# A change to a kernel

A Trainium2 kernel in raw Bass. Each change is traced through the code before it is run; then its result is given, and at the end why.

## The inputs

The reference program's inputs, by name, type and shape:

~~~text
L0_attn_hidden_states: float32 [1, 2048, 512]
L0_attn_w_qkv: float32 [1536, 512]
L0_attn_b_qkv: float32 [1536]
L0_ffn_gate_w: float32 [16, 512]
L0_ffn_sgate_w: float32 [1, 512]
L0_ffn_w13: float32 [16, 704, 512]
L0_ffn_w2: float32 [16, 512, 352]
L0_ffn_shared_gate_up_w: float32 [2816, 512]
L0_ffn_shared_down_w: float32 [512, 1408]
L0_c: float32 [1, 512]
L0_wmod: float32 [512, 3072]
~~~

## The kernel

This version passes the check below. Parts that the changes do not touch are left out, as marked.

~~~python
import numpy as np
import concourse.bass as bass
from concourse import mybir
from concourse.alu_op_type import AluOpType as ALU
from contextlib import ExitStack
F32 = mybir.dt.float32
F32R = mybir.dt.float32r
BF16 = mybir.dt.bfloat16
I32 = mybir.dt.int32
U32 = mybir.dt.uint32
ACT = mybir.ActivationFunctionType
X = mybir.AxisListType.X
P = 128
TOKENS = 2048
DIM = 512
HEADS = 16
HEAD = DIM // HEADS
KC = DIM // P
TT = TOKENS // P
EXPERTS = 16
TOP = 4
INNER = 352
# ... lines 23 to 25 left out
def staged(eng, n, stages, period=2, peeled=0):
    leads = [lead for _, lead in stages]
    start, end = peeled - min(leads), n - max(leads)
    end -= (end - start) % period
    def step(s):
        for stage, lead in stages:
            if 0 <= s + lead < n:
                stage(s + lead, (s + lead) % period)
    for s in range(-max(leads), start):
        step(s)
    with eng.Fori(0, (end - start) // period) as i:
        for u in range(period):
            for stage, lead in stages:
                stage(period * i + (start + u + lead), (start + u + lead) % period)
    for s in range(end, n - min(leads)):
        step(s)
def settle(eng, settled):
    eng.sem_inc(settled, 1)
def tile_of(ap, t):
    if isinstance(t, int):
        return ap[:, t]
    return ap[:, bass.ds(t, 1)].squeeze(1)
def rows_of(dram, t, rows=P):
    return dram[bass.ds(t * rows, rows), :]
def norm_and_project(nc, persist, x, w_qkv_t, b_qkv, rope, c, w_mod_t):
    ctx = ExitStack()
    with ctx:
        def sb(name, shape, dt=F32):
            return ctx.enter_context(nc.sbuf_tensor(name, shape, dt))
        def sem(name):
            return ctx.enter_context(nc.semaphore(name))
# ... lines 57 to 79 left out
        ident = persist.ident
        R, V = persist.R, persist.V
# ... lines 82 to 114 left out
        const_step = sem("const_step")
# ... lines 116 to 119 left out
        block = ctx.enter_context(nc.Block())
        @block.sync
        def _(sync):
# ... lines 123 to 149 left out
        def _(pool):
# ... lines 151 to 163 left out
            for part in range(2):
                nc.gpsimd.affine_select(out=own_tile[:], in_=own_tile[:], compare_op=ALU.not_equal, fill=1.0,
                                        base=-TT * part, pattern=[[-1, TT]],
                                        channel_multiplier=1).then_inc(const_step, 1)
# ... lines 168 to 184 left out
        def _(act):
# ... lines 186 to 207 left out
        def _(vec):
# ... lines 209 to 220 left out
            base = 3
# ... lines 222 to 280 left out
        def _(pe):
# ... lines 282 to 364 left out
def merged(prepare, attend):
# ... lines 366 to 369 left out
    total, work = sum(cost(k, e) for k, e in prepare), sum(share(k, e) for k, e in attend)
    out, left, spent, done = [], list(prepare), 0.0, 0.0
    for kind, e in attend:
# ... lines 373 to 381 left out
    for kind, e in events:
        out.append((kind, dict(e, use=use, turned=turned.get((e["hh"], e["g"])) if kind == "M" else 0)))
# ... lines 384 to 387 left out
def attention(nc, persist):
    prepare, M_UNITS = prepare_events()
    first, BLOCKS = attend_events(first=True)
    first, _ = numbered(merged(prepare, first))
    both, STEP_USES = numbered(merged(prepare, attend_events()[0]))
    last, _ = numbered(attend_events(last=True)[0])
    prepare, FIRST_USES = numbered(prepare)
    SLICES = TT // SLICE
    CREDITS = 2
    ctx = ExitStack()
    with ctx:
        def sb(name, shape, dt=F32):
            return ctx.enter_context(nc.sbuf_tensor(name, shape, dt))
        def psum(name, shape):
            return ctx.enter_context(nc.psum_tensor(name, shape, F32))
        def sem(name):
            return ctx.enter_context(nc.semaphore(name))
        R, V, ident = persist.R, persist.V, persist.ident
# ... lines 406 to 419 left out
        ps_x = psum("ps_x", [P, DIM])
# ... lines 421 to 435 left out
        block = ctx.enter_context(nc.Block())
# ... lines 437 to 470 left out
        def _(pool):
            def handle(eng, kind, q, u, e, ahead):
                if kind == "T" and e["g"] == TT // SLICE - 1 and e["kind"] == 1:
                    eng.wait_ge(x_ready, ahead + 1)
                    if e["hh"] == 0:
                        nc.gpsimd.tensor_copy(v_pair[u][:], V[:, :, bass.ds(q * 2, 2), :]).then_inc(v_ready, 1)
                    if not isinstance(q, int) or q < PAIRS - 1:
                        build(nc.gpsimd, q + 1, e["hh"])
            for i in range(2):
                for j in range(2):
                    nc.gpsimd.memset(kT[i][j][STACK:P, :].bitcast(F32), 1.0).then_inc(rows_set, 1)
            pool.wait_ge(rows_set, 4)
            pool.wait_ge(stack_ready, BUILD)
            build(nc.gpsimd, 0, 1)
            walk(handle)(pool)
        @block.scalar
        def _(act):
            def handle(eng, kind, q, u, e, ahead):
                if kind == "T":
                    g = e["g"]
                    dst = (kT, qT)[e["kind"]][u][e["hh"]][0:STACK, g * DIM:(g + 1) * DIM]
                    eng.wait_ge(x_ready, ahead + 1)
                    nc.scalar.activation(dst, ps_x[0:STACK, :], ACT.Copy).then_inc(x_taken, 1)
                elif kind == "S":
                    b, n = e["b"] % 2, q * BLOCKS + e["b"]
                    eng.wait_ge(s_ready, n + 1)
                    eng.wait_ge(p_used, n + 1)
                    nc.scalar.activation(probs[b][:, :, e["skip"]:], ps_s[b][:, :, e["skip"]:], ACT.Exp,
                                         scale=HEAD ** -0.5).then_inc(p_ready, 1)
                elif kind == "E":
                    eng.wait_ge(p_used, q * BLOCKS + (e["blocks"] + CREDITS))
                    eng.wait_ge(x_ready, ahead)
                    nc.scalar.activation(o_sb[:, 0], ps_o[0:HEAD + 1, :], ACT.Copy).then_inc(o_taken, 1)
            walk(handle)(act)
        @block.vector
        def _(vec):
# ... lines 507 to 546 left out
        def _(pe):
# ... lines 548 to 550 left out
            def handle(eng, kind, q, u, e, ahead):
# ... lines 552 to 602 left out
                elif kind == "O":
                    eng.wait_ge(o_taken, (q * SLICES + (e["s"] + 1)) * 2)
                    settle(eng, persist.settled)
                    for j in range(SLICE):
                        for hh in range(2):
                            at = (j * 2 + hh) * (HEAD + 1)
# ... lines 609 to 612 left out
SLOTS = 2 * P
SLOT_TILES = (TOKENS * TOP - EXPERTS) // SLOTS + EXPERTS
MOST = TOKENS // SLOTS
LOGITS = EXPERTS + 1
def norm_and_route(nc, persist, x, gates_t):
    ctx = ExitStack()
    with ctx:
        def sb(name, shape, dt=F32):
            return ctx.enter_context(nc.sbuf_tensor(name, shape, dt))
        def sem(name):
            return ctx.enter_context(nc.semaphore(name))
        R, ident = persist.R, persist.ident
        h2T_hi, h2T_lo = persist.wide_hi, persist.wide_lo
# ... lines 626 to 630 left out
        x1 = sb("x1", [P, 2, DIM])
# ... lines 632 to 647 left out
        picked = sb("picked", [P, TT, TOP, EXPERTS])
# ... lines 649 to 657 left out
        slot_number = sb("slot_number", [P, TT, TOP])
        passed = sb("passed", [P, SLOT_TILES, EXPERTS])
        tile_number = sb("tile_number", [P, SLOT_TILES])
        expert_iota = sb("expert_iota", [P, EXPERTS])
        full_iota = sb("full_iota", [P, 1, MOST])
        tile_iota = sb("tile_iota", [P, SLOT_TILES, 1])
# ... lines 664 to 670 stand in the diff
        ps_pos = ctx.enter_context(nc.psum_tensor("ps_pos", [P, TT, EXPERTS], F32))
        ps_count = ctx.enter_context(nc.psum_tensor("ps_count", [P, EXPERTS, 1], F32))
# ... lines 673 to 678 left out
        x1_stored = [sem(f"x1_stored{i}") for i in range(2)]
# ... lines 680 to 694 left out
        route_step = sem("route_step")
        member_ready = sem("member_ready")
# ... lines 697 to 702 stand in the diff
        def _(sync):
            sync.dma_start(mod[:], persist.mod_dram[:, 0:3]).then_inc(consts_loaded, 16)
            sync.dma_start(gate_raw[:], gates_t).then_inc(consts_loaded, 16)
            for u in range(2):
                sync.dma_start(x_in[:, u], rows_of(x, u)).then_inc(x_loaded[u], 16)
# ... lines 708 to 725 stand in the diff
            nc.gpsimd.iota(expert_iota[:], [[1, EXPERTS]], base=0, channel_multiplier=0,
                           allow_small_or_imprecise_dtypes=True).then_inc(const_ready, 1)
            nc.gpsimd.iota(full_iota[:], [[SLOTS, MOST]], base=0, channel_multiplier=0,
                           allow_small_or_imprecise_dtypes=True).then_inc(const_ready, 1)
# ... lines 730 to 742 stand in the diff
                nc.gpsimd.tensor_tensor(h2[:, u], h2[:, u], mod[:, 2], ALU.mult).then_inc(h2_scaled, 1)
                pool.wait_ge(h2_scaled, t + 1)
                nc.gpsimd.tensor_tensor(h2[:, u], h2[:, u], mod[:, 1], ALU.add).then_inc(h2_ready, 1)
            staged(pool, TT, [(modulate, 2)])
            pool.wait_ge(cleared, 16)
        @block.scalar
        def _(act):
            act.wait_ge(consts_loaded, 32)
            nc.scalar.activation(gate_hi[:], gate_raw[:], ACT.Copy).then_inc(gate_hi_ready, 1)
            def std(t, u):
                act.wait_ge(var_ready, t + 1)
                nc.scalar.activation(small[:, 1:2], small[:, 0:1], ACT.Sqrt).then_inc(std_ready, 1)
            def split_hi(t, u):
                act.wait_ge(h2T_summed, t + 1)
                nc.scalar.activation(h2T_hi[:, :, bass.ds(t * P, P)], ps_t[u][:].rearrange("p (k n) -> p k n", n=P),
                                     ACT.Copy).then_inc(hi_ready, 1)
            def store_h2(t, u):
                act.wait_ge(h2_ready, t + 1)
                act.dma_start(rows_of(persist.h2_dram, t), h2[:, u]).then_inc(h2_stored[u], 16)
            staged(act, TT, [(std, 2), (store_h2, 1), (split_hi, 1)])
            for n in range(TOKENS // DIM):
                act.wait_ge(logitsT_summed, n + 1)
                nc.scalar.activation(logitsT[:, n * DIM:(n + 1) * DIM], ps_l[n % 2][0:LOGITS, :],
                                     ACT.Copy).then_inc(logitsT_ready, 1)
            act.wait_ge(shifted_ready, 1)
            nc.scalar.activation(exps[:], shifted[:], ACT.Exp).then_inc(exps_ready, 1)
            nc.scalar.activation(gate_exp[:], logits[:, :, EXPERTS], ACT.Exp, scale=-1.0).then_inc(exps_ready, 1)
        @block.vector
        def _(vec):
# ... lines 772 to 774 left out
            def residual(t, u):
                vec.wait_ge(x_loaded[u], 16 * (t // 2 + 1) if isinstance(t, int) else (t - u) * 8 + 16)
                vec.wait_ge(x1_stored[u], 16 * (t // 2) if isinstance(t, int) else (t - u) * 8)
                nc.vector.tensor_tensor(x1[:, u], tile_of(R, t)[:, 0:DIM], mod[:, 0], ALU.mult).then_inc(scaled, 1)
                vec.wait_ge(scaled, t + 1)
                nc.vector.tensor_tensor(x1[:, u], x1[:, u], x_in[:, u], ALU.add).then_inc(x1_ready, 1)
                vec.wait_ge(x1_ready, t + 1)
            def normalise(t, u):
                s = t * NORM_STEPS
                nc.vector.bn_stats(stats[:], x1[:, u]).then_inc(norm_step, 1)
# ... lines 785 to 788 left out
                nc.vector.tensor_scalar(small[:, 0:1], mv[:, 1:2], EPS, None, ALU.add).then_inc(var_ready, 1)
# ... lines 790 to 792 left out
                vec.wait_ge(h2_stored[u], 16 * (t // 2) if isinstance(t, int) else (t - u) * 8)
                nc.vector.tensor_scalar(h2[:, u], x1[:, u], mv[:, 0:1], small[:, 2:3],
                                        ALU.subtract, ALU.mult).then_inc(xn_ready, 1)
# ... lines 796 to 825 left out
            each = [P, TT, TOP, EXPERTS]
# ... lines 827 to 850 left out
        def _(pe):
# ... lines 852 to 868 left out
            pe.wait_ge(logitsT_ready, TOKENS // DIM)
# ... lines 870 to 882 left out
SPANS = TOKENS // DIM
def shared_expert(nc, persist, w_shared_t):
    GU = KC * 2 * P
    ctx = ExitStack()
    with ctx:
        def sb(name, shape, dt=F32):
# ... lines 889 to 895 stand in the diff
        silu = [sb(f"sh_silu{i}", [P, DIM]) for i in range(2)]
        act_sb = [sb(f"sh_act{i}", [P, DIM]) for i in range(2)]
        a_hi = [sb(f"sh_a_hi{i}", [P, DIM], F32R) for i in range(2)]
        a_lo = [sb(f"sh_a_lo{i}", [P, DIM], F32R) for i in range(2)]
# ... lines 900 to 906 stand in the diff
        w_hi_ready = sem("sh_hi_ready")
        w_lo_ready = sem("sh_lo_ready")
# ... lines 909 to 912 left out
        a_hi_ready = sem("a_hi_ready")
        a_lo_ready = sem("a_lo_ready")
# ... lines 915 to 926 stand in the diff
                sync.wait_ge(w_hi_ready, j - 1)
                sync.wait_ge(w_lo_ready, j - 1)
                sync.dma_start(raw[u][:], w_shared_t[bass.ds(j, 1)].rearrange("o p n -> p (o n)")).then_inc(loaded[u], 16)
            with sync.Fori(0, (CHUNKS - 2) // 2) as i:
                for u in (0, 1):
                    load(2 * i + 2 + u, u)
            load(CHUNKS - 1, 0)
        @block.gpsimd
        def _(pool):
            def enter(t, u):
# ... lines 937 to 953 stand in the diff
                act.wait_ge(loaded[u], 16 * (j // 2 + 1) if isinstance(j, int) else (j - u) * 8 + 16)
                nc.scalar.activation(w_hi[u][:], raw[u][:], ACT.Copy).then_inc(w_hi_ready, 1)
            def hidden(t, u):
                v = u % 2
                if u % SPANS == 1 and not (isinstance(t, int) and t > N - SPANS):
                    j = chunk_of(t, u)
                    act.wait_ge(y_ready, (t - u % SPANS) * 4)
                    split_weights(j + 1, (u // SPANS + 1) % 2)
                act.wait_ge(gu_ready, t + 1)
                nc.scalar.activation(silu[v][:], ps_gu[v][:, 0], ACT.Silu).then_inc(silu_ready, 1)
                act.wait_ge(act_ready, t + 1)
                nc.scalar.activation(a_hi[v][:], act_sb[v][:], ACT.Copy).then_inc(a_hi_ready, 1)
            split_weights(0, 0)
# ... lines 967 to 972 stand in the diff
                vec.wait_ge(w_hi_ready, j + 1)
                nc.vector.tensor_tensor(w_lo[u][:], raw[u][:], w_hi[u][:].bitcast(F32), ALU.subtract).then_inc(w_lo_ready, 1)
            def hidden(t, u):
                v = u % 2
                vec.wait_ge(silu_ready, t + 1)
                nc.vector.tensor_tensor(act_sb[v][:], silu[v][:], ps_gu[v][:, 1], ALU.mult).then_inc(act_ready, 1)
                vec.wait_ge(a_hi_ready, t + 1)
                nc.vector.tensor_tensor(a_lo[v][:], act_sb[v][:], a_hi[v][:].bitcast(F32), ALU.subtract).then_inc(a_lo_ready, 1)
                if u % SPANS == 1 and not (isinstance(t, int) and t > N - SPANS):
                    split_weights(chunk_of(t, u) + 1, (u // SPANS + 1) % 2)
            def add(t, u):
                for c in range(4):
# ... lines 985 to 996 stand in the diff
                    pe.wait_ge(w_lo_ready, chunk_of(t, u) + 1)
                if not (isinstance(t, int) and t < 2):
                    pe.wait_ge(act_ready, t - 1)
                cols = bass.ds((u % SPANS) * DIM, DIM)
                for half in range(2):
                    for k in range(KC):
                        at = (2 * k + half) * P
# ... lines 1004 to 1007 left out
            def down(t, u):
                w, v = (u // SPANS) % 2, u % 2
                pe.wait_ge(a_lo_ready, t + 1)
                for c in range(4):
                    rows = slice(c * P, (c + 1) * P)
                    pe.wait_ge(y_added, 4 * t + (c + 1))
                    nc.tensor.matmul(ps_y[c][:], a_lo[v][:, rows], w_hi[w][:, GU:], start=True, stop=False)
                    nc.tensor.matmul(ps_y[c][:], a_hi[v][:, rows], w_lo[w][:, GU:], start=False, stop=False)
                    nc.tensor.matmul(ps_y[c][:], a_hi[v][:, rows], w_hi[w][:, GU:], start=False,
                                     stop=True).then_inc(y_ready, 1)
# ... lines 1018 to 1022 left out
def routed_experts(nc, persist, w_experts, w_tails):
    ctx = ExitStack()
    with ctx:
        def sb(name, shape, dt=F32):
            return ctx.enter_context(nc.sbuf_tensor(name, shape, dt))
        def sem(name):
            return ctx.enter_context(nc.semaphore(name))
        ident = persist.ident
        raw = [sb(f"ex_raw{i}", [P, W13 + W2]) for i in range(2)]
        flat_hi = persist.wide_hi[:].rearrange("p k n -> p (k n)")
        flat_lo = persist.wide_lo[:].rearrange("p k n -> p (k n)")
        w13_hi = [flat_hi[:, i * W13:(i + 1) * W13] for i in range(2)]
# ... lines 1035 to 1043 stand in the diff
        xT_lo = [sb(f"xT_lo{i}", [P, KC, SLOTS], F32R) for i in range(2)]
        silu = sb("ex_silu", [P, 3, SLOTS])
        hidden = sb("ex_hidden", [P, 3, SLOTS])
        a_hi = [sb(f"ex_a_hi{i}", [P, 3, SLOTS], F32R) for i in range(2)]
        a_lo = [sb(f"ex_a_lo{i}", [P, 3, SLOTS], F32R) for i in range(2)]
        y_sb = [sb(f"y_sb{i}", [P, 2, DIM]) for i in range(2)]
        ps_x = ctx.enter_context(nc.psum_tensor("ex_ps_x", [P, KC, SLOTS], F32))
        ps_gu = [ctx.enter_context(nc.psum_tensor(f"ex_ps_gu{i}", [P, 2, SLOTS], F32)) for i in range(3)]
        ps_y = ctx.enter_context(nc.psum_tensor("ex_ps_y", [P, 2, DIM], F32))
        table_loaded = sem("table_loaded")
        table_step = sem("table_step")
        table_turned = sem("table_turned")
        table_ready = sem("table_ready")
# ... lines 1057 to 1068 left out
        hidden_ready = sem("hidden_ready")
        a_hi_ready = sem("ex_a_hi_ready")
# ... lines 1071 to 1084 stand in the diff
                    sync.wait_ge(w2_lo_ready, 2 * t - 2)
                e = sync.value_load(persist.tile_expert[0:1, t:t + 1] if isinstance(t, int) else
                                    persist.tile_expert[0:1, bass.ds(t, 1)], min_val=0, max_val=EXPERTS - 1)
                sync.dma_start(raw[u][:, 0:W13 + 2 * DIM],
# ... lines 1089 to 1104 stand in the diff
                nc.gpsimd.tensor_copy(now[u][:], slot_tok[:, 2 * t:2 * t + 2] if isinstance(t, int) else
                                      slot_tok[:, bass.ds(2 * t, 2)]).then_inc(now_ready, 1)
                pool.wait_ge(now_ready, t + 1)
                settle(pool, persist.settled)
                for c in range(2):
# ... lines 1110 to 1116 stand in the diff
                act.wait_ge(x_turned, t + 1)
                nc.scalar.activation(xT_hi[u][:], ps_x[:], ACT.Copy).then_inc(x_hi_ready, 1)
            def split_w13(t, u):
                act.wait_ge(w_loaded[u], arrivals(t, u, 32))
                if not (isinstance(t, int) and t < 2):
                    act.wait_ge(gu_ready, 3 * t - 3)
                nc.scalar.activation(w13_hi[u], raw[u][:, 0:W13], ACT.Copy).then_inc(w13_hi_ready, 1)
            def split_w2(t, u):
                if not (isinstance(t, int) and t < 2):
                    act.wait_ge(y_ready, 2 * t - 2)
                nc.scalar.activation(w2_hi[u][:, 0:2 * DIM], raw[u][:, W13:W13 + 2 * DIM],
                                     ACT.Copy).then_inc(w2_hi_ready, 1)
                nc.scalar.activation(w2_hi[u][0:TAIL, 2 * DIM:], raw[u][0:TAIL, W13 + 2 * DIM:],
                                     ACT.Copy).then_inc(w2_hi_ready, 1)
            def activate(t, u):
                for m, (a, b) in enumerate(PARTS):
                    act.wait_ge(gu_ready, 3 * t + (m + 1))
                    nc.scalar.activation(silu[0:b - a, m], ps_gu[m][0:b - a, 0], ACT.Silu).then_inc(silu_ready, 1)
# ... lines 1135 to 1153 stand in the diff
            def split_w13(t, u):
                vec.wait_ge(w13_hi_ready, t + 1)
                nc.vector.tensor_tensor(w13_lo[u], raw[u][:, 0:W13], w13_hi[u].bitcast(F32),
                                        ALU.subtract).then_inc(w13_lo_ready, 1)
            def split_w2(t, u):
# ... lines 1159 to 1163 left out
            def multiply(t, u):
                vec.wait_ge(a_lo_ready, 3 * t)
                for m, (a, b) in enumerate(PARTS):
                    vec.wait_ge(silu_ready, 3 * t + (m + 1))
                    nc.vector.tensor_tensor(hidden[0:b - a, m], silu[0:b - a, m], ps_gu[m][0:b - a, 1],
                                            ALU.mult).then_inc(hidden_ready, 1)
                for m, (a, b) in enumerate(PARTS):
# ... lines 1171 to 1183 stand in the diff
                for c in range(2):
                    for k in range(KC):
                        last = nc.tensor.transpose(ps_x[:, k, c * P:(c + 1) * P], rows[u][:, c, k * P:(k + 1) * P], ident[:])
                last.then_inc(x_turned, 1)
            def up(t, u):
                pe.wait_ge(x_lo_ready, t + 1)
                pe.wait_ge(w13_lo_ready, t + 1)
                for m, (a, b) in enumerate(PARTS):
                    if not (isinstance(t, int) and t == 0):
                        pe.wait_ge(hidden_ready, 3 * t + (m - 2))
                    for half in range(2):
                        for k in range(KC):
                            at = (2 * k + half) * INNER
# ... lines 1197 to 1200 left out
            def down(t, u):
                pe.wait_ge(a_lo_ready, 3 * t + 3)
                pe.wait_ge(w2_lo_ready, 2 * t + 2)
                for c in range(2):
                    if not (isinstance(t, int) and t == 0):
                        pe.wait_ge(y_taken, 2 * t + (c - 1))
                    for m, (a, b) in enumerate(PARTS):
                        at = slice(m * DIM, (m + 1) * DIM)
                        cols = slice(c * P, (c + 1) * P)
                        for n, (h, w) in enumerate(((a_lo, w2_hi), (a_hi, w2_lo), (a_hi, w2_hi))):
                            last = nc.tensor.matmul(ps_y[:, c], h[u][0:b - a, m, cols], w[u][0:b - a, at],
# ... lines 1212 to 1300 stand in the diff
    def kept(name, shape, dt=F32):
# ... lines 1302 to 1311 stand in the diff
            return stack.enter_context(nc.sbuf_tensor(name, shape, dt))
        persist.wide_hi = sb(whole, "wide_hi", [P, KC, TOKENS], F32R)
        persist.wide_lo = sb(whole, "wide_lo", [P, KC, TOKENS], F32R)
        persist.ident = sb(whole, "ident", [P, P])
        persist.ident_bf = sb(whole, "ident_bf", [P, P], BF16)
        persist.mask = sb(whole, "mask", [P, P], BF16)
        persist.own_tile = sb(whole, "own_tile", [32, TT], BF16)
        persist.top_weight = sb(whole, "top_weight", [P, TT, 8])
        persist.slots = sb(whole, "slots", [P, TT, TOP], I32)
        persist.token_id = sb(whole, "token_id", [P, TT], I32)
        persist.shared_gate = sb(whole, "shared_gate", [P, TT])
        persist.tile_expert = sb(whole, "tile_expert", [P, SLOT_TILES], I32)
        with ExitStack() as attending:
            persist.R = sb(attending, "R", [P, TT, 2 * DIM])
            with ExitStack() as values:
                persist.V = sb(values, "V", [P, TT, HEADS, HEAD + 1])
# ... lines 1328 to 1337 stand in the diff
    cos, sin = np.cos(angle), np.sin(angle)
    table = np.stack([np.concatenate([cos, cos], 1), np.concatenate([-sin, sin], 1)], 1)
    return np.ascontiguousarray(table.reshape(TT, P, 2, HEAD).transpose(1, 0, 2, 3).astype(np.float32))
def chunked(w):
    return np.ascontiguousarray(w.T.reshape(-1, P, w.shape[0]).transpose(1, 0, 2))
# ... lines 1343 to 1363 left out
def kernel(**inputs):
# ... lines 1365 to 1368 left out
    arrays, args = {}, []
    for name in _INS:
# ... lines 1371 to 1377 stand in the diff
~~~

## The check

Each version is built for the chip and then run in the instruction-level simulator with its race detector on. The run must end, and the outputs must be finite and agree with the reference within bounds. A version can fail by a data race, a semaphore race, a deadlock, NaN or inf, wrong values, a read of memory that it has not written, or a refusal by the build. The simulator fills memory that was never written with NaN and refuses most reads of bytes that still belong to an earlier tile.

## Change 1, to the kernel above

~~~diff
--- before.py
+++ after.py
@@ -664,7 +664,8 @@
         before = sb("before", [P, EXPERTS, EXPERTS])
         earlier_tok = sb("earlier_tok", [P, P], BF16)
         ones_bf = sb("ones_bf", [P, P], BF16)
-        no_token = sb("no_token", [P, SLOT_TILES * 2], I32)
+        empty_slot = sb("empty_slot", [SLOT_TILES, SLOTS, 2], I32)
+        zeros = sb("zeros", [P, DIM])
         ps_t = [ctx.enter_context(nc.psum_tensor(f"ps_h{i}", [P, DIM], F32)) for i in range(2)]
         ps_l = [ctx.enter_context(nc.psum_tensor(f"ps_l{i}", [P, DIM], F32)) for i in range(2)]
         ps_g = ctx.enter_context(nc.psum_tensor("ps_g", [P, TT, LOGITS], F32))
@@ -697,6 +698,8 @@
         counted = sem("counted")
         const_step = sem("const2_step")
         const_ready = sem("const2_ready")
+        zeros_ready = sem("zeros_ready")
+        rows_cleared = sem("rows_cleared")
         cleared = sem("cleared")
         block = ctx.enter_context(nc.Block())
         @block.sync
@@ -708,18 +711,23 @@
             with sync.Fori(0, TT // 2 - 1) as i:
                 for u in (0, 1):
                     sync.wait_ge(x1_ready, 2 * i + u + 1)
-                    sync.dma_start(rows_of(persist.x1_dram, 2 * i + u), x1[:, u]).then_inc(x1_stored[u], 16)
+                    sync.dma_start(rows_of(persist.out, 2 * i + u), x1[:, u]).then_inc(x1_stored[u], 16)
                     sync.dma_start(x_in[:, u], rows_of(x, 2 * i + u + 2)).then_inc(x_loaded[u], 16)
             for u in range(2):
                 sync.wait_ge(x1_ready, TT - 2 + u + 1)
-                sync.dma_start(rows_of(persist.x1_dram, TT - 2 + u), x1[:, u]).then_inc(x1_stored[u], 16)
-            sync.wait_ge(const_ready, 1)
+                sync.dma_start(rows_of(persist.out, TT - 2 + u), x1[:, u]).then_inc(x1_stored[u], 16)
+            sync.wait_ge(zeros_ready, 1)
+            for rows in (persist.out, persist.h2_dram):
+                for c in range(SLOTS // P):
+                    sync.dma_start(rows_of(rows, TT + c), zeros[:]).then_inc(rows_cleared, 16)
+            sync.wait_ge(rows_cleared, 32 * (SLOTS // P))
             for u in range(2):
                 sync.wait_ge(x1_stored[u], 16 * (TT // 2))
                 sync.wait_ge(h2_stored[u], 16 * (TT // 2))
         @block.gpsimd
         def _(pool):
-            nc.gpsimd.memset(no_token[:].bitcast(F32), 0.0).then_inc(const_ready, 1)
+            nc.gpsimd.memset(zeros[:], 0.0).then_inc(zeros_ready, 1)
+            nc.gpsimd.memset(empty_slot[:].bitcast(F32), 0.0).then_inc(const_step, 1)
             nc.gpsimd.memset(before[:], 1.0).then_inc(const_step, 1)
             nc.gpsimd.memset(earlier_tok[:], 1.0).then_inc(const_step, 1)
             nc.gpsimd.memset(ones_bf[:], 1.0).then_inc(const_ready, 1)
@@ -730,13 +738,14 @@
             nc.gpsimd.iota(tile_iota[:], [[1, SLOT_TILES]], base=0, channel_multiplier=0,
                            allow_small_or_imprecise_dtypes=True).then_inc(const_ready, 1)
             nc.gpsimd.iota(persist.token_id[:], [[P, TT]], base=0, channel_multiplier=1).then_inc(const_ready, 1)
-            pool.wait_ge(const_step, 2)
+            pool.wait_ge(const_step, 3)
+            nc.gpsimd.iota(empty_slot[:, :, 0], [[1, SLOTS]], base=TOKENS, channel_multiplier=0).then_inc(const_ready, 1)
             nc.gpsimd.affine_select(out=before[:], in_=before[:], compare_op=ALU.is_gt, fill=0.0, base=0,
                                     pattern=[[1, EXPERTS], [-1, EXPERTS]], channel_multiplier=0).then_inc(const_ready, 1)
             nc.gpsimd.affine_select(out=earlier_tok[:], in_=earlier_tok[:], compare_op=ALU.is_gt, fill=0.0, base=0,
                                     pattern=[[1, P]], channel_multiplier=-1).then_inc(const_ready, 1)
             pool.wait_ge(const_ready, 8)
-            pool.dma_start(persist.slot_token.rearrange("(p c) o -> p (c o)", p=P), no_token[:]).then_inc(cleared, 16)
+            pool.dma_start(persist.slot_table.rearrange("(c p) o -> c p o", p=SLOTS), empty_slot[:]).then_inc(cleared, 16)
             pool.wait_ge(consts_loaded, 32)
             def modulate(t, u):
                 pool.wait_ge(xn_ready, t + 1)
@@ -889,7 +898,7 @@
             return ctx.enter_context(nc.sbuf_tensor(name, shape, dt))
         def sem(name):
             return ctx.enter_context(nc.semaphore(name))
-        h2T_hi, h2T_lo, total = persist.wide_hi, persist.wide_lo, persist.shared_sum
+        h2T_hi, h2T_lo, total = persist.wide_hi, persist.wide_lo, sb("shared_sum", [P, TT, DIM])
         raw = [sb(f"sh_raw{i}", [P, GU + DIM]) for i in range(2)]
         w_hi = [sb(f"sh_hi{i}", [P, GU + DIM], F32R) for i in range(2)]
         w_lo = [sb(f"sh_lo{i}", [P, GU + DIM], F32R) for i in range(2)]
@@ -900,7 +909,10 @@
         ps_gu = [ctx.enter_context(nc.psum_tensor(f"ps_gu{i}", [P, 2, DIM], F32)) for i in range(2)]
         ps_y = [ctx.enter_context(nc.psum_tensor(f"ps_y{i}", [P, DIM], F32)) for i in range(4)]
         put_slot = [sb(f"put_slot{i}", [P, TOP], I32) for i in range(2)]
-        put_token = [sb(f"put_token{i}", [P, 1], I32) for i in range(2)]
+        entry = [sb(f"entry{i}", [P, TOP, 2], I32) for i in range(2)]
+        gate_loaded = sem("gate_b_loaded")
+        share_ready = sem("share_ready")
+        share_added = sem("share_added")
         put_copied = sem("put_copied")
         put = [sem(f"put{i}") for i in range(2)]
         loaded = [sem(f"sh_loaded{i}") for i in range(2)]
@@ -915,12 +927,14 @@
         y_ready = sem("y_ready")
         y_added = sem("y_added")
         block = ctx.enter_context(nc.Block())
+        CREDITS = 4
         N = CHUNKS * SPANS
         PERIOD = 2 * SPANS
         def chunk_of(t, u):
             return t // SPANS if isinstance(t, int) else (t - u % SPANS) // SPANS
         @block.sync
         def _(sync):
+            sync.dma_start(persist.gate_b[:], persist.mod_dram[:, 3]).then_inc(gate_loaded, 16)
             for j in range(2):
                 sync.dma_start(raw[j][:], w_shared_t[j]).then_inc(loaded[j], 16)
             def load(j, u):
@@ -937,17 +951,23 @@
                 if not (isinstance(t, int) and t < 2):
                     pool.wait_ge(put[u], 16 * TOP * (t // 2) if isinstance(t, int) else (t - u) * (8 * TOP))
                 nc.gpsimd.tensor_copy(put_slot[u][:], tile_of(persist.slots, t)).then_inc(put_copied, 1)
-                nc.gpsimd.tensor_copy(put_token[u][:], persist.token_id[:, t:t + 1] if isinstance(t, int) else
-                                      persist.token_id[:, bass.ds(t, 1)]).then_inc(put_copied, 1)
-                pool.wait_ge(put_copied, 2 * t + 2)
+                number = persist.token_id[:, t:t + 1] if isinstance(t, int) else persist.token_id[:, bass.ds(t, 1)]
+                nc.gpsimd.tensor_copy(entry[u][:, :, 0], number.to_broadcast([P, TOP])).then_inc(put_copied, 1)
+                nc.gpsimd.tensor_copy(entry[u][:].bitcast(F32)[:, :, 1],
+                                      tile_of(persist.top_weight, t)[:, 0:TOP]).then_inc(put_copied, 1)
+                pool.wait_ge(put_copied, 3 * t + 3)
                 settle(pool, persist.settled)
                 for j in range(TOP):
-                    pool.indirect_dma_start(persist.slot_token,
+                    pool.indirect_dma_start(persist.slot_table,
                                             bass.IndirectOffsetOnAxis(ap=put_slot[u][:, j:j + 1], axis=0),
-                                            put_token[u][:], None).then_inc(put[u], 16)
+                                            entry[u][:, j], None).then_inc(put[u], 16)
             staged(pool, TT, [(enter, 0)], peeled=2)
             for u in range(2):
                 pool.wait_ge(put[u], 16 * TOP * (TT // 2))
+            for c in range(TT):
+                pool.wait_ge(share_ready, c + 1)
+                pool.dma_start(rows_of(persist.out, c), total[:, c], accum_op=ALU.add).then_inc(share_added, 16)
+            pool.wait_ge(share_added, 16 * TT)
         @block.scalar
         def _(act):
             def split_weights(j, u):
@@ -967,6 +987,7 @@
             staged(act, N, [(hidden, 0)], PERIOD)
         @block.vector
         def _(vec):
+            vec.wait_ge(gate_loaded, 16)
             nc.vector.memset(total[:], 0.0).then_inc(zeroed, 1)
             vec.wait_ge(zeroed, 1)
             def split_weights(j, u):
@@ -985,12 +1006,18 @@
                     vec.wait_ge(y_ready, 4 * t + (c + 1))
                     row = total[:, (u % SPANS) * 4 + c]
                     nc.vector.tensor_tensor(row, row, ps_y[c][:], ALU.add).then_inc(y_added, 1)
+                if isinstance(t, int) and t >= N - SPANS:
+                    vec.wait_ge(y_added, CREDITS + 4 * t + 4)
+                    for c in range(4):
+                        n = (t % SPANS) * 4 + c
+                        nc.vector.scalar_tensor_tensor(total[:, n], total[:, n], persist.shared_gate[:, n:n + 1],
+                                                       persist.gate_b[:], ALU.mult, ALU.mult).then_inc(share_ready, 1)
             split_weights(0, 0)
             staged(vec, N, [(hidden, 0), (add, -1)], PERIOD)
         @block.tensor
         def _(pe):
             pe.wait_ge(zeroed, 1)
-            pe.sem_inc(y_added, 4)
+            pe.sem_inc(y_added, CREDITS)
             def up(t, u):
                 w, v = (u // SPANS) % 2, u % 2
                 if u % SPANS == 0:
@@ -1035,9 +1062,11 @@
         w13_lo = [flat_lo[:, i * W13:(i + 1) * W13] for i in range(2)]
         w2_hi = [sb(f"w2_hi{i}", [P, W2], F32R) for i in range(2)]
         w2_lo = [sb(f"w2_lo{i}", [P, W2], F32R) for i in range(2)]
-        slot_rows = sb("slot_rows", [2 * SLOT_TILES, P], I32)
-        slot_rows_f = sb("slot_rows_f", [2 * SLOT_TILES, P])
+        slot_rows = sb("slot_rows", [2 * SLOT_TILES, P, 2], I32)
+        slot_rows_f = sb("slot_rows_f", [2 * SLOT_TILES, 2, P])
         slot_tok = sb("slot_tok", [P, 2 * SLOT_TILES], I32)
+        slot_weight = sb("slot_weight", [P, 2 * SLOT_TILES])
+        dest = [sb(f"dest{i}", [P, 2], I32) for i in range(2)]
         now = [sb(f"now{i}", [P, 2], I32) for i in range(2)]
         rows = [sb(f"rows{i}", [P, 2, DIM]) for i in range(2)]
         xT_hi = [sb(f"xT_hi{i}", [P, KC, SLOTS], F32R) for i in range(2)]
@@ -1071,14 +1100,15 @@
         a_lo_ready = sem("ex_a_lo_ready")
         y_ready = sem("ex_y_ready")
         y_taken = sem("y_taken")
-        y_stored = [sem(f"y_stored{i}") for i in range(2)]
+        dest_ready = sem("dest_ready")
+        added = [sem(f"added{i}") for i in range(2)]
         block = ctx.enter_context(nc.Block())
         N = SLOT_TILES
         def arrivals(t, u, each=16):
             return each * (t // 2 + 1) if isinstance(t, int) else (t - u) * (each // 2) + each
         @block.sync
         def _(sync):
-            sync.dma_start(slot_rows[:], persist.slot_token.rearrange("(c p) o -> c (p o)", p=P)).then_inc(table_loaded, 16)
+            sync.dma_start(slot_rows[:], persist.slot_table.rearrange("(c p) o -> c p o", p=P)).then_inc(table_loaded, 16)
             def load(t, u):
                 if not (isinstance(t, int) and t < 2):
                     sync.wait_ge(w2_hi_ready, 2 * t - 2)
@@ -1089,16 +1119,10 @@
                                w_experts[bass.ds(e, 1)].rearrange("o p n -> p (o n)")).then_inc(w_loaded[u], 16)
                 sync.dma_start(raw[u][0:TAIL, W13 + 2 * DIM:],
                                w_tails[bass.ds(e, 1)].rearrange("o p n -> p (o n)")).then_inc(w_loaded[u], 16)
-            def store(t, u):
-                sync.wait_ge(y_taken, 2 * t + 2)
-                to = persist.y_dram[bass.ds(t * SLOTS, SLOTS), :].rearrange("(c p) n -> p c n", p=P)
-                sync.dma_start(to, y_sb[u][:]).then_inc(y_stored[u], 16)
-            staged(sync, N, [(load, 2), (store, -1)])
-            for u in range(2):
-                sync.wait_ge(y_stored[u], 16 * ((N + 1 - u) // 2))
+            staged(sync, N, [(load, 2)], peeled=2)
         @block.gpsimd
         def _(pool):
-            pool.wait_ge(table_ready, 1)
+            pool.wait_ge(table_ready, 2)
             def gather(t, u):
                 if not (isinstance(t, int) and t < 2):
                     pool.wait_ge(x_turned, t - 1)
@@ -1110,7 +1134,20 @@
                     pool.indirect_dma_start(rows[u][:, c], None, persist.h2_dram,
                                             bass.IndirectOffsetOnAxis(ap=now[u][:, c:c + 1], axis=0)
                                             ).then_inc(gathered[u], 16)
-            staged(pool, N, [(gather, 2)], peeled=2)
+            def add(t, u):
+                pool.wait_ge(y_taken, 2 * t + 2)
+                if not (isinstance(t, int) and t == 0):
+                    pool.wait_ge(added[1 - u], 32 * ((t + 1) // 2) if isinstance(t, int) else (t + u) * 16)
+                nc.gpsimd.tensor_copy(dest[u][:], slot_tok[:, 2 * t:2 * t + 2] if isinstance(t, int) else
+                                      slot_tok[:, bass.ds(2 * t, 2)]).then_inc(dest_ready, 1)
+                pool.wait_ge(dest_ready, t + 1)
+                settle(pool, persist.settled)
+                for c in range(2):
+                    pool.indirect_dma_start(persist.out, bass.IndirectOffsetOnAxis(ap=dest[u][:, c:c + 1], axis=0),
+                                            y_sb[u][:, c], None, compute_op=ALU.add).then_inc(added[u], 16)
+            staged(pool, N, [(gather, 3), (add, -1)], peeled=2)
+            for u in range(2):
+                pool.wait_ge(added[u], 32 * ((N + 1 - u) // 2))
         @block.scalar
         def _(act):
             def x_hi(t, u):
@@ -1135,19 +1172,16 @@
                 for m, (a, b) in enumerate(PARTS):
                     act.wait_ge(hidden_ready, 3 * t + (m + 1))
                     nc.scalar.activation(a_hi[u][0:b - a, m], hidden[0:b - a, m], ACT.Copy).then_inc(a_hi_ready, 1)
-            def take_y(t, u):
-                if not (isinstance(t, int) and t < 2):
-                    act.wait_ge(y_stored[u], arrivals(t, u) - 16)
-                for c in range(2):
-                    act.wait_ge(y_ready, 2 * t + (c + 1))
-                    nc.scalar.activation(y_sb[u][:, c], ps_y[:, c], ACT.Copy).then_inc(y_taken, 1)
-            staged(act, N, [(x_hi, 1), (split_w13, 1), (activate, 0), (take_y, -1), (split_w2, 1)])
+            staged(act, N, [(x_hi, 1), (split_w13, 1), (activate, 0), (split_w2, 1)])
         @block.vector
         def _(vec):
             vec.wait_ge(table_loaded, 16)
-            nc.vector.tensor_copy(slot_rows_f[:], slot_rows[:]).then_inc(table_step, 1)
-            vec.wait_ge(table_turned, 1)
-            nc.vector.tensor_copy(slot_tok[:], ps_x[:].rearrange("p k n -> p (k n)")[:, 0:2 * SLOT_TILES]).then_inc(table_ready, 1)
+            nc.vector.tensor_copy(slot_rows_f[:, 0], slot_rows[:, :, 0]).then_inc(table_step, 1)
+            nc.vector.tensor_copy(slot_rows_f[:, 1], slot_rows[:].bitcast(F32)[:, :, 1]).then_inc(table_step, 1)
+            vec.wait_ge(table_turned, 2)
+            nc.vector.tensor_copy(slot_tok[:], ps_x[:, 0, 0:2 * SLOT_TILES]).then_inc(table_ready, 1)
+            nc.vector.tensor_copy(slot_weight[:], ps_x[:, 1, 0:2 * SLOT_TILES]).then_inc(table_ready, 1)
+            vec.wait_ge(table_ready, 2)
             def x_lo(t, u):
                 vec.wait_ge(x_hi_ready, t + 1)
                 nc.vector.tensor_tensor(xT_lo[u][:], ps_x[:], xT_hi[u][:].bitcast(F32), ALU.subtract).then_inc(x_lo_ready, 1)
@@ -1171,13 +1205,22 @@
                     vec.wait_ge(a_hi_ready, 3 * t + (m + 1))
                     nc.vector.tensor_tensor(a_lo[u][0:b - a, m], hidden[0:b - a, m], a_hi[u][0:b - a, m].bitcast(F32),
                                             ALU.subtract).then_inc(a_lo_ready, 1)
-            staged(vec, N, [(x_lo, 1), (split_w13, 1), (multiply, 0), (split_w2, 1)])
+            def weigh(t, u):
+                if not (isinstance(t, int) and t < 2):
+                    vec.wait_ge(added[u], 32 * (t // 2) if isinstance(t, int) else (t - u) * 16)
+                for c in range(2):
+                    vec.wait_ge(y_ready, 2 * t + (c + 1))
+                    weight = slot_weight[:, 2 * t + c:2 * t + c + 1] if isinstance(t, int) else slot_weight[:, bass.ds(2 * t + c, 1)]
+                    nc.vector.scalar_tensor_tensor(y_sb[u][:, c], ps_y[:, c], weight, persist.gate_b[:],
+                                                   ALU.mult, ALU.mult).then_inc(y_taken, 1)
+            staged(vec, N, [(x_lo, 1), (split_w13, 1), (multiply, 0), (split_w2, 1), (weigh, -1)])
         @block.tensor
         def _(pe):
-            pe.wait_ge(table_step, 1)
-            nc.tensor.transpose(ps_x[:].rearrange("p k n -> p (k n)")[:, 0:2 * SLOT_TILES], slot_rows_f[:],
-                                ident[0:2 * SLOT_TILES, 0:2 * SLOT_TILES]).then_inc(table_turned, 1)
-            pe.wait_ge(table_ready, 1)
+            pe.wait_ge(table_step, 2)
+            for n in range(2):
+                nc.tensor.transpose(ps_x[:, n, 0:2 * SLOT_TILES], slot_rows_f[:, n],
+                                    ident[0:2 * SLOT_TILES, 0:2 * SLOT_TILES]).then_inc(table_turned, 1)
+            pe.wait_ge(table_ready, 2)
             def turn(t, u):
                 pe.wait_ge(gathered[u], arrivals(t, u, 32))
                 pe.wait_ge(x_lo_ready, t)
@@ -1212,89 +1255,6 @@
                                                     start=m == 0 and n == 0, stop=m == 2 and n == 2)
                     last.then_inc(y_ready, 1)
             staged(pe, N, [(turn, 1), (up, 0), (down, -1)], peeled=1)
-def combine(nc, persist, out):
-    ctx = ExitStack()
-    with ctx:
-        def sb(name, shape, dt=F32):
-            return ctx.enter_context(nc.sbuf_tensor(name, shape, dt))
-        def sem(name):
-            return ctx.enter_context(nc.semaphore(name))
-        RING = 4
-        gate_b = sb("gate_b", [P, DIM])
-        at = [sb(f"at{i}", [P, TOP], I32) for i in range(RING)]
-        picked = [sb(f"picked_rows{i}", [P, TOP, DIM]) for i in range(RING)]
-        x1 = [sb(f"x1_in{i}", [P, DIM]) for i in range(RING)]
-        mixed = [sb(f"mixed{i}", [P, DIM]) for i in range(RING)]
-        result = [sb(f"result{i}", [P, DIM]) for i in range(RING)]
-        gate_loaded = sem("gate_b_loaded")
-        x1_loaded = [sem(f"x1_loaded{i}") for i in range(RING)]
-        at_ready = sem("at_ready")
-        picked_in = [sem(f"picked_in{i}") for i in range(RING)]
-        mix_base = sem("mix_base")
-        mix_step = sem("mix_step")
-        gated = sem("gated")
-        result_ready = sem("result_ready")
-        stored = [sem(f"stored{i}") for i in range(RING)]
-        block = ctx.enter_context(nc.Block())
-        def arrivals(t, u, each=16):
-            return each * (t // RING + 1) if isinstance(t, int) else (t - u) * (each // RING) + each
-        @block.sync
-        def _(sync):
-            sync.dma_start(gate_b[:], persist.mod_dram[:, 3]).then_inc(gate_loaded, 16)
-            def load(t, u):
-                if not (isinstance(t, int) and t < RING):
-                    sync.wait_ge(result_ready, t + (1 - RING))
-                sync.dma_start(x1[u][:], rows_of(persist.x1_dram, t)).then_inc(x1_loaded[u], 16)
-            def store(t, u):
-                sync.wait_ge(result_ready, t + 1)
-                sync.dma_start(rows_of(out, t), result[u][:]).then_inc(stored[u], 16)
-            staged(sync, TT, [(load, 2), (store, -1)], RING, peeled=RING)
-            for u in range(RING):
-                sync.wait_ge(stored[u], 16 * (TT // RING))
-        @block.gpsimd
-        def _(pool):
-            def gather(t, u):
-                if not (isinstance(t, int) and t < RING):
-                    pool.wait_ge(mix_step, TOP * t - TOP * (RING - 1))
-                nc.gpsimd.tensor_copy(at[u][:], tile_of(persist.slots, t)).then_inc(at_ready, 1)
-                pool.wait_ge(at_ready, t + 1)
-                settle(pool, persist.settled)
-                for j in range(TOP):
-                    pool.indirect_dma_start(picked[u][:, j], None, persist.y_dram,
-                                            bass.IndirectOffsetOnAxis(ap=at[u][:, j:j + 1], axis=0)
-                                            ).then_inc(picked_in[u], 16)
-            pool.wait_ge(gate_loaded, 16)
-            staged(pool, TT, [(gather, 1)], RING, peeled=RING)
-        @block.scalar
-        def _(act):
-            def scale_shared(t, u):
-                if not (isinstance(t, int) and t < RING):
-                    act.wait_ge(gated, t + (1 - RING))
-                gate = persist.shared_gate[:, t:t + 1] if isinstance(t, int) else persist.shared_gate[:, bass.ds(t, 1)]
-                nc.scalar.activation(mixed[u][:], tile_of(persist.shared_sum, t), ACT.Copy, scale=gate).then_inc(mix_base, 1)
-            staged(act, TT, [(scale_shared, 0)], RING, peeled=RING)
-        @block.vector
-        def _(vec):
-            vec.wait_ge(gate_loaded, 16)
-            def add_expert(t, u, j):
-                vec.wait_ge(mix_step, t * TOP + j)
-                nc.vector.scalar_tensor_tensor(mixed[u][:], picked[u][:, j], tile_of(persist.top_weight, t)[:, j:j + 1],
-                                               mixed[u][:], ALU.mult, ALU.add).then_inc(mix_step, 1)
-            def mix(t, u):
-                vec.wait_ge(mix_base, t + 1)
-                vec.wait_ge(picked_in[u], arrivals(t, u, 16 * TOP))
-                add_expert(t, u, 0)
-            def gate_result(t, u):
-                vec.wait_ge(mix_step, TOP * t + TOP)
-                if not (isinstance(t, int) and t < RING):
-                    vec.wait_ge(stored[u], arrivals(t, u) - 16)
-                nc.vector.tensor_tensor(result[u][:], mixed[u][:], gate_b[:], ALU.mult).then_inc(gated, 1)
-            def add_residual(t, u):
-                vec.wait_ge(gated, t + 1)
-                vec.wait_ge(x1_loaded[u], arrivals(t, u))
-                nc.vector.tensor_tensor(result[u][:], result[u][:], x1[u][:], ALU.add).then_inc(result_ready, 1)
-            staged(vec, TT, [(mix, 0), (gate_result, -1), (lambda t, u: add_expert(t, u, 1), 0), (add_residual, -1),
-                             (lambda t, u: add_expert(t, u, 2), 0), (lambda t, u: add_expert(t, u, 3), 0)], RING, peeled=RING)
 class Kept:
     pass
 def adaln_block(nc, x, w_qkv_t, b_qkv, rope, c, w_mod_t, gates_t, w_shared_t, w_experts, w_tails, out):
@@ -1302,10 +1262,9 @@
         return nc.dram_tensor(name, shape, dt, kind="Internal").ap()
     persist = Kept()
     persist.mod_dram = kept("mod_dram", [P, 4, DIM])
-    persist.x1_dram = kept("x1_dram", [TOKENS, DIM])
-    persist.h2_dram = kept("h2_dram", [TOKENS, DIM])
-    persist.slot_token = kept("slot_token", [SLOT_TILES * SLOTS, 1], I32)
-    persist.y_dram = kept("y_dram", [SLOT_TILES * SLOTS, DIM])
+    persist.out = out
+    persist.h2_dram = kept("h2_dram", [TOKENS + SLOTS, DIM])
+    persist.slot_table = kept("slot_table", [SLOT_TILES * SLOTS, 2], I32)
     with ExitStack() as whole:
         persist.settled = whole.enter_context(nc.semaphore("settled"))
         def sb(stack, name, shape, dt=F32):
@@ -1328,10 +1287,9 @@
                 norm_and_project(nc, persist, x, w_qkv_t, b_qkv, rope, c, w_mod_t)
                 attention(nc, persist)
             norm_and_route(nc, persist, x, gates_t)
-        persist.shared_sum = sb(whole, "shared_sum", [P, TT, DIM])
+        persist.gate_b = sb(whole, "gate_b", [P, DIM])
         shared_expert(nc, persist, w_shared_t)
         routed_experts(nc, persist, w_experts, w_tails)
-        combine(nc, persist, out)
 def rope_table():
     inv = (1.0 / np.float32(10000.0) ** (np.arange(0, HEAD, 2, dtype=np.float32) / np.float32(HEAD))).astype(np.float32)
     angle = np.arange(TOKENS, dtype=np.float32)[:, None] * inv[None, :]
@@ -1371,7 +1329,7 @@
         a = np.ascontiguousarray(laid[name])
         arrays[f"in_{name}"] = a
         args.append(nc.dram_tensor(f"in_{name}", a.shape, mybir.dt.from_np(a.dtype), kind="ExternalInput").ap())
-    out = nc.dram_tensor("out", [TOKENS, DIM], F32, kind="ExternalOutput").ap()
+    out = nc.dram_tensor("out", [TOKENS + SLOTS, DIM], F32, kind="ExternalOutput").ap()
     adaln_block(nc, *args, out)
     r = _run(nc, [arrays], core_ids=[0])
-    return r.results[0]["out"].reshape(1, TOKENS, DIM)
+    return r.results[0]["out"][:TOKENS].reshape(1, TOKENS, DIM)
~~~

### Trace

**Step 1. The diff, hunk by hunk.**
- `norm_and_route`: `no_token` becomes `empty_slot` [47, 256, 2] plus `zeros` [P, 512]. `zeros_ready` and `rows_cleared` are new.
- sync: x1 rows go to `persist.out`; four zero stores follow.
- pool: memsets, an added iota, `const_step` 3, and the table clear.
- `shared_expert`: `shared_sum` becomes local; `entry`, `gate_loaded`, `share_ready`, `share_added` and `CREDITS` appear. Slot entries hold token and weight, and the share is scaled and added to `out`.
- `routed_experts`: a two-column table, `slot_weight`, `dest`, `dest_ready` and `added`. The store and `take_y` go; pool `add` and vector `weigh` come; gather lead is now 3.
- `combine` is removed. `out` and `h2_dram` have 2304 rows, `gate_b` is kept, and the host slices.

**Step 2. Constants.** Does the count of 8 still hold? `const_ready` comes from `ones_bf`, `expert_iota`, `full_iota`, `tile_iota`, `token_id`, the new iota and two `affine_select`: eight. `const_step` comes from `empty_slot`, `before`, `earlier_tok`: three. `pool.wait_ge(const_step, 3)` therefore puts the strided iota after its memset, across Q7 cores too. Other readers of `const_ready` are in left-out lines.

**Step 3. Table clear.** SLOT_TILES = 8176 // 256 + 16 = 47. The DRAM side `(c p) o -> c p o` with p=256 is [47, 256, 2], equal to the source. The empty entry at position k holds token 2048 + k and weight bits 0. `cleared` is awaited before the block ends.

**Step 4. Padding rows.** `rows_of(rows, TT + c)` gives rows 2048..2175 and 2176..2303, inside 2304. Four DMAs give 64, and the wait is 32 * 2 = 64. `zeros_ready` orders the memset before them. All of `out` and `h2_dram` is written: x1 and h2 for 0..2047, zeros above. Both `x1_stored` semaphores reach 128 before the block closes, so later accumulates meet landed data.

**Step 5. Space.** Routing grows by 2048 + 2048 - 376 = 3720 bytes per partition; its total cannot be formed from the printed lines. Afterwards `shared_sum` (32 KiB) leaves the routed phase, and `gate_b` costs 2 KiB.

**Step 6. `enter`.** Three copies per t, wait `3 * t + 3`: t=0 gives 3, t=15 gives 48. Reuse of `entry[u]` waits `put[u]` at 64 * (t // 2); at symbolic t=2 it is (2-0)*32 = 64, both DMA sets of t=0 landed. The weight goes through an F32 view at both ends, so no conversion spoils it. `entry[u][:, j]` is [P, 2], matching a table row. The four scatters target different slots.

**Step 7. Shared share.** Is the `isinstance` branch reached for all last four t? `load(CHUNKS - 1, 0)` makes CHUNKS odd, so N = 4 mod 8. In `staged`, start = 1, end = N, and (N-1) % 8 = 3, so end becomes N-3. The epilogue has s = N-3..N, so `add` gets t = N-4..N-1 as ints, exactly `t >= N - SPANS`. n runs 0..15 in order.

`y_added` holds 4 credits plus 4(t+1) after the adds; the wait is `CREDITS + 4 * t + 4`, equal. This closes the same-engine read-after-write that the Trainium skill's VectorE page warns about. `gate_loaded` is awaited first on vector. Both tensor inputs start at partition 0.

**Step 8. Accumulates of the share.** Pool waits `share_ready` c+1 and adds `total[:, c]` into rows 128c..128c+127. The rows are disjoint, so the lost update that the Trainium skill's DMA page describes for overlapping accumulates cannot occur. Issuing from GpSimd is what that page requires. `share_added` 256 is awaited in full.

**Step 9. Reading the table.** `slot_rows` is [94, 128, 2]. Token and weight copies give `table_step` 2. The transposes write `ps_x[:, 0, 0:94]` and `ps_x[:, 1, 0:94]`, both in the first bank (1 KiB per k). Does the second disturb the first? A first matmul clears bits, not data, and nothing accumulates here. Vector reads after `table_turned` 2. Pool, PE and vector all wait `table_ready` 2, so `slot_tok`, `slot_weight` and the freed PSUM are ordered.

**Step 10. Gather at lead 3.** Pool: start = 2+1 = 3, end = 44, reduced to 43, 20 trips. The prologue gathers 0..5, and the first loop trip gathers 6 and 7. Gather t waits `x_turned` t-1, meaning turn(t-2) is done, so `rows[u]` and `now[u]` are free. Gather(2) at s=-1 needs turn(0), which PE reaches without any add. Last: gather(46) at s=43. Indices reach 2303, inside `h2_dram`.

**Step 11. `add`.** y_taken 2t+2 covers both halves. The previous add: t=1 waits `added[0]` 32; t=2 symbolic waits `added[1]` (2+0)*16 = 32; t=3 waits `added[0]` 64; t=46 waits `added[1]` 32 * 23. All equal complete sets, so each tile's accumulates are serialised against the previous tile. The wait of add(t-1) on `added[u]` also frees `dest[u]`. The final waits are 32*24 and 32*23, matching 24 even and 23 odd tiles.

Do the two DMAs of one tile, which nothing orders, touch a common row? A tile belongs to one expert, a token picks an expert once, and empties have 2048 + k with k unique in 0..255. `base=TOKENS, pattern [[1, SLOTS]]` closes it: all 256 rows differ. Repeats between tiles are covered by `added[1 - u]`.

**Step 12. `weigh`.** Vector is not peeled: start = 1, so weigh(0) is symbolic. Its wait is (0-0)*16 = 0, harmless; t=2 waits 32, add(0) landed, and t=3 waits 32 on the other. `y_sb[u]` is free each time. Operands: one PSUM tensor, one SBUF tensor, one SBUF pointer; legal. PE's `y_taken` 2t+(c-1) now counts vector increments: bank c of `ps_y` is rewritten only after weigh(t-1) half c. Collision is excluded, as c takes a 2 KiB bank.

**Step 13. Deadlock.** In step s, weigh(s-1) waits down(s-1), which follows up(s). up(s) needs hidden of s-1 and w13_lo of s; down(s-1) needs a_lo and w2_lo of s-1 and y_taken of weigh(s-2): all earlier on vector. ACT's split_w2(s+1) waits down(s-1) too, and vector's split_w2 follows it; no edge returns to weigh(s-1). weigh(s-1) needs add(s-3), behind gather(s+1), which needs turn(s-1). No cycle. At the tail, pool's add(46) waits only for weigh(46).

**Step 14. Removed waits.** sync keeps only `load`: start 0, end 44, loop t from 2, raw reuse still under w2_hi and w2_lo 2t-2. `y_stored` has no remaining printed waiter.

**Step 15. Values.** out = x1 + gate*shared_gate*shared + sum of gate*weight*y, the removed formula distributed. Padding gets zero rows with weight 0, so it stays finite.

**Step 16. Forecast.** No fault was found. The riskiest new access is the read-modify-write of `persist.out` by indirect DMAs; `pool.wait_ge(added[1 - u], ...)` together with the distinct empty rows closes it. What remains is how the race detector treats the two unordered accumulates of one tile, and space in the routing phase. A pass is expected.

Verdict before the run: it passes the check (chance of passing: 86 in 100).

### Result

The version passed the check.

## Why change 1 passed

A near version was refused by the build:

~~~text
AssertionError: ran out of SBUF while allocating tensor y_sb1 (dt.float32[128, 2, 512]); need 4096B, have 896B (base=228448, top=229344)
  line 1334, in kernel: adaln_block(nc, *args, out)
  line 1293, in adaln_block: routed_experts(nc, persist, w_experts, w_tails)
  line 1075, in routed_experts: y_sb = [sb(f"y_sb{i}", [P, 2, DIM]) for i in range(2)]
  line 1051, in sb: return ctx.enter_context(nc.sbuf_tensor(name, shape, dt))
~~~

From that version to this one (the hunks that bear on the fault; 10 others are left out):

~~~diff
--- before.py
+++ after.py
@@ -898,5 +899,5 @@
         def sem(name):
             return ctx.enter_context(nc.semaphore(name))
-        h2T_hi, h2T_lo, total = persist.wide_hi, persist.wide_lo, persist.shared_sum
+        h2T_hi, h2T_lo, total = persist.wide_hi, persist.wide_lo, sb("shared_sum", [P, TT, DIM])
         raw = [sb(f"sh_raw{i}", [P, GU + DIM]) for i in range(2)]
         w_hi = [sb(f"sh_hi{i}", [P, GU + DIM], F32R) for i in range(2)]
@@ -965,5 +967,6 @@
             for c in range(TT):
                 pool.wait_ge(share_ready, c + 1)
-                pool.dma_start(rows_of(persist.out, c), total[:, c], accum_op=ALU.add).then_inc(persist.share_added, 16)
+                pool.dma_start(rows_of(persist.out, c), total[:, c], accum_op=ALU.add).then_inc(share_added, 16)
+            pool.wait_ge(share_added, 16 * TT)
         @block.scalar
         def _(act):
@@ -1289,5 +1289,4 @@
             norm_and_route(nc, persist, x, gates_t)
         persist.gate_b = sb(whole, "gate_b", [P, DIM])
-        persist.shared_sum = sb(whole, "shared_sum", [P, TT, DIM])
         shared_expert(nc, persist, w_shared_t)
         routed_experts(nc, persist, w_experts, w_tails)
~~~

Space in `routed_experts` was the easiest thing to break. The line that keeps it right is `total = ... sb("shared_sum", [P, TT, DIM])`, allocated in the context of `shared_expert` and so gone before the routed phase. It takes 16 * 512 * 4 = 32768 B per partition.

The near version put `persist.shared_sum = sb(whole, ...)` in the outer stack. The message reports that `y_sb1` needed 4096 B and had 896 B, so it was 3200 B short. With the buffer released, about 29568 B remain, padding aside.

The passing kernel before the change also held `shared_sum` in `whole`. What protected it was smaller needs: the change adds `gate_b` 2048 B, 512 B each for `slot_rows` and `slot_rows_f`, `slot_weight` 376 B and `dest` 16 B. That is 3464 B, more than the shortfall.

The early release is sound because the last reader of `total` is the accumulate into `persist.out`, and `pool.wait_ge(share_added, 16 * TT)` holds the block open until all 16 have landed. The space rule comes from the message and the scoping from the code.

Accumulate order rests on `added[1 - u]` between tiles and on distinct padding rows within one. The near version stopped at the build, so its other differences were not run.

The trace in hindsight. The forecast was right. Step 5 touched the deciding place ("leaves the routed phase") but formed no total; steps 8 and 11 closed the accumulates.

Step 6 is false in "both DMA sets of t=0 landed": 64 is one set of four scatters, 4 * 16. Step 13 is false in "waits only for weigh(46)": `add(46)` also waits `added[1]` at 32 * 23 = 736, as step 11 says; no cycle follows.

The result settles both doubts of step 16 for this check: the routing phase fits, and the detector accepts a tile's two accumulates. It settles nothing about the chip. Step 6's distinct slots and step 11's "a token picks an expert once" and one expert per tile rest on left-out lines.

To carry over. When a change adds buffers to a late phase, add up that phase's growth in bytes and check which large buffers are still held by an outer stack. If one is released earlier, find the wait for full completion of its last DMA reader before its block ends.
